# Multi-batch cross-attention followed by a block-quantised gated feed-forward layer

A Trainium2 kernel in raw Bass, and a series of changes to it. Each change is traced through the code, then its result is given.

The kernel computes, per batch, a layernorm, a 16-head cross-attention with additive bias and mask, and an output projection with residual. A gated feed-forward layer then runs over ROWS tiles of 128 rows, with activations and weights rounded in blocks of 16. Each engine has its own instruction stream: TensorE does matmuls and transposes into PSUM, VectorE adds bias and takes row extremes and block maxima, ScalarE evaluates activations and evacuates PSUM, GpSimd does SBUF products, and SP issues loads and stores. Attention runs 32 software-pipelined steps per batch with a ring of 14 probability slots and three stack slots; the feed-forward loop works on several row tiles per step, with buffers alternating by `par`. Order between engines comes from counting semaphores, raised mostly by `then_inc` and awaited by `wait_ge`.

## The inputs

The reference program's inputs, by name, type and shape:

~~~text
x: float32 [8, 512, 256]
ctx_1024: float32 [8, 512, 256]
fside_1xSxS2_0: float32 [1, 512, 512]
mask_BxS2_bk0: bool [8, 512]
L0_xattn_in_proj_w: float32 [768, 256]
L0_xattn_in_proj_b: float32 [768]
L0_xattn_out_proj_w: float32 [256, 256]
L0_xattn_out_proj_b: float32 [256]
L0_ffn_w_gate: float32 [704, 256]
L0_ffn_w_up: float32 [704, 256]
L0_ffn_w_down: float32 [256, 704]
~~~

## The kernel

This version passes the check below. Parts that the changes do not touch are left out, as marked.

~~~python
from contextlib import ExitStack
import concourse.bass as bass
from concourse import mybir
P = 128
F32 = mybir.dt.float32
F32R = mybir.dt.float32r
U32 = mybir.dt.uint32
U8 = mybir.dt.uint8
ALU = mybir.AluOpType
ACT = mybir.ActivationFunctionType
AX = mybir.AxisListType
H, D = 16, 16
BLOCK = 16
MASKED = -(2.0 ** 100)
BIG = 3.0e38
LN_EPS = 1e-5
MIN_SCALE = 1e-12
MAGIC = 1.5 * 2.0 ** 22
PULL = 31.0 * 2.0 ** 17
TIE_DOWN = 1.0 + 2.0 ** -22
def xattn_ffn(nc, x, ctx, bias, mask, w_in, b_in, w_out, b_out, w_gate, w_up, w_down, out):
    B, S, E = x.shape
    I = w_gate.shape[0]
    NT = S // P
    EC = E // P
    SC = S // P
    ROWS = B * NT
    IC = -(-I // P)
    ILAST = I - (IC - 1) * P
    NXB, NHB = E // BLOCK, I // BLOCK
    SCALE = float(D) ** -0.5
    assert (S, E, EC, NT) == (512, 256, 2, 4) and 2 * I <= 3 * 512
    N_OCT = 2 * B
    STEPS = 16
    TILES = 2 * STEPS
    T_LAG = 4
    V_LAG = 8
    RING = 14
    VW = D + 1
# ... lines 40 to 44 left out
    with cx:
        def sb(name, shape, dt=F32):
            return cx.enter_context(nc.sbuf_tensor(name, shape, dt))
        def sem(name):
            return cx.enter_context(nc.semaphore(name))
# ... lines 50 to 57 left out
        def cut(*shape):
            n = 1
            for s in shape:
                n *= s
            a = att[:, used[0]:used[0] + n]
            used[0] += n
            assert used[0] <= att.shape[1], used[0]
            names = "abcd"[:len(shape)]
            if len(shape) == 1:
                return a
            return a.rearrange(f"p ({' '.join(names)}) -> p {' '.join(names)}",
                               **{k: s for k, s in zip(names[1:], shape[1:])})
# ... lines 70 to 109 left out
        SLOTS = 3
        stack = sb("stack", [P, SLOTS, 2, 3, S], F32R)
        planes = nc.dram_tensor("qk_planes", [8, 2, 3, D, S], F32, kind="Internal").ap()
        GU = 2 * I
        w_gu_high = stack[:, (2 * N_OCT - 3) % SLOTS, :, :, :].rearrange("p x k s -> p (x k s)")[:, 0:EC * GU].rearrange("p (c n) -> p c n", c=EC)
        w_gu_low = sb("w_gu_low", [P, EC, GU], F32R)
        WPC = 512
        PIECES = 3 * IC // 2
# ... lines 118 to 123 left out
        def wq(z):
            return w_slot[:, (0, 1, 2, 4)[z % 6], :] if z % 6 < 4 else w_slot2[:, z % 6 - 4, :]
        def wt(z):
            return w_slot[:, 5 if z % 2 and z >= 3 else 3, :]
# ... lines 128 to 132 left out
        def loads_of(z):
            return sum(32 if p[0] < 2 and p[1] == IC - 2 else 16 for p in map(piece_rows, range(z % 6, z + 1, 6)))
        def lows_of(z):
            return sum(1 for i in range(z) if piece_rows(i)[0] < 2)
        used[0] = at_bias
        f_xc = cut(E)
        f_xn = cut(2, E)
        f_xy = cut(2, E)
        f_xa = cut(E)
        f_xt = cut(E)
        f_xq = cut(2, E)
        f_s = cut(2, NHB + NXB)
        f_r = cut(NHB + NXB)
        assert used[0] <= at_xn
        used[0] = 0
        f_xqT_high, f_xqT_low = (q_hl[:, i, :].rearrange("p (a c t) -> p a c t", a=2, c=EC) for i in range(2))
        f_sil = cut(2, I)
        f_h = cut(I)
        f_hy = cut(2, I)
        f_ha = cut(I)
        f_hu = cut(I)
        f_hq = cut(2, IC * P)
        f_hqT = cut(2, IC, P)
        f_out = cut(2, E)
        assert used[0] <= at_bias
        psum = cx.enter_context(nc.psum_tensor("psum", [P, 8, 512], F32))
        ps_score, ps_O = psum[:, 0:3, :], psum[:, 6, :]
        ps_T = (psum[:, 3, :], psum[:, 7, :])
        M0, M1 = psum[:, 4, :], psum[:, 5, :]
        DRAIN_T = [psum[:, (0, 2, 1)[i % 3], :] for i in range(8)]
        ps_gu = psum[:, 0:3, :].rearrange("p b n -> p (b n)")
        ps_x, ps_h = psum[:, 3, :], psum[:, 4:6, :].rearrange("p b n -> p (b n)")
        ps_y, ps_am = psum[:, 6, :].rearrange("p (i n) -> p i n", i=2), psum[:, 7, 0:NHB + NXB]
        x0_in, xnext_in, xrest_in, x2_in, w_in_sem, w_out_sem, ctx_in, mask_in, small_in = (
            sem(n) for n in ("x0_in", "xnext_in", "xrest_in", "x2_in", "w_in", "w_out", "ctx_in", "mask_in", "small_in"))
        bias_in = [sem(f"bias_in{t}") for t in range(NT)]
        waited = sem("waited")
        const_step, ident_ready = sem("const_step"), sem("ident_ready")
        bq_ready, vv_zero = sem("bq_ready"), sem("vv_zero")
        wT_ready, wT_taken = sem("wT_ready"), sem("wT_taken")
        woT_ready, woT_taken = sem("woT_ready"), sem("woT_taken")
        score_ready, biased = sem("score_ready"), sem("biased")
        less_pool, less_act = sem("less_pool"), sem("less_act")
        T_ready, exp_ready = sem("T_ready"), sem("exp_ready")
        pv_ready, O_taken = sem("pv_ready"), sem("O_taken")
        ot_ready, inv_ready, ot_taken = sem("ot_ready"), sem("inv_ready"), sem("ot_taken")
# ... lines 179 to 218 left out
        def wait(eng, s, value):
            if isinstance(value, int) and value <= 0:
                return
            eng.wait_ge(s, value)
        def batches(eng, body):
            for b in range(B):
                body(b)
        def plain(eng):
            eng.sem_inc(waited, 1)
        def is_first(b):
            return b == 0
        def is_last(b):
            return b == B - 1
        def has_next2(b):
            return b + 2 < B
# ... lines 234 to 236 left out
        def exists(n):
            return 0 <= n < N_OCT
        def parts(s):
            return s // 8, s % 2, (s % 8) // 2
        def by_act(n, s, r):
            return r == 1 and (s % 4 != 0 or (n >= N_OCT - 3))
# ... lines 243 to 249 left out
        SCORE_BANK = [j % 3 for j in range(2 * TILES - 1)] + [1]
        def back_of(j):
            return next(d for d in range(1, 8) if SCORE_BANK[(j - d) % (2 * TILES)] == SCORE_BANK[j])
        WEIGHTS_AT = {8: (0, M0), 10: (1, M0), 12: (2, M0), 16: (3, M1), 21: (4, M0), 23: (5, M0), 25: (6, M0), 28: (7, M1),
                      31: (8, M0)}
        WEIGHT_BEGIN = [(B - 2, 16), (B - 2, 20), (B - 2, 24), (B - 1, 1), (B - 1, 4), (B - 1, 7), (B - 1, 11), (B - 1, 14), (B - 1, 18)]
        def pieces_at(b, S_, later):
            return [z for z in range(PIECES) if WEIGHT_BEGIN[z] == (b, S_ - later)]
        def row_tiles(n):
            return range(-2, 6), (6, ROWS - 2), range(ROWS - 2, ROWS + 4)
        def ffn_head(step, *iterations):
            for n in iterations:
                step(n, n % 2)
        def ffn_loop(eng, step, start=-2):
            first, (lo, hi), last = row_tiles(0)
            for n in first:
                if n >= start:
                    step(n, n % 2)
            UNROLL = 6
            assert lo % UNROLL == 0 and (hi - lo) % UNROLL == 0
            with eng.Fori(lo // UNROLL, hi // UNROLL) as group:
                for i in range(UNROLL):
                    step(group * UNROLL + i, i % 2)
            for n in last:
                step(n, n % 2)
        def live(m):
            return not isinstance(m, int) or 0 <= m < ROWS
        def one(m):
            return bass.ds(m, 1)
        def blocks(a):
            return a.rearrange("p (n k) -> p n k", k=BLOCK)
        def spread(a, n):
            return a.unsqueeze(2).to_broadcast([P, n, BLOCK])
# ... lines 283 to 289 left out
        def stacked_count(quad):
            return 64 * (quad // SLOTS + 1) + (320 if quad % SLOTS == 0 else 0)
        @block.sync
        def _(sp):
            sp.dma_start(x1[:, 0:NT, :], x_v[:, 0:NT, :]).then_inc(x0_in, 16)
            sp.dma_start(ctx_n[:, :, :], ctx_v[:, 0]).then_inc(ctx_in, 16)
            w_in_v = w_in.rearrange("(c p) e -> p c e", p=P)
            sp.dma_start(w_nat[:, 0:4, :], w_in_v[:, 0:4, :]).then_inc(w_in_sem, 16)
            with nc.allow_non_contiguous_dma(reason="biases, 4 bytes a row"):
                sp.dma_start(b_qk[:, :], b_in[0:2 * E].rearrange("(c p) -> p c", p=P)).then_inc(small_in, 16)
            sp.dma_start(bv_bc, b_in[2 * E:3 * E].rearrange("(o e) -> o e", o=1).to_broadcast([P, E])).then_inc(small_in, 16)
            sp.dma_start(bo_bc, b_out.rearrange("(o e) -> o e", o=1).to_broadcast([P, E])).then_inc(small_in, 16)
            sp.dma_start(mask_u8[:, :], mask[0:1, :].to_broadcast([P, S])).then_inc(mask_in, 16)
            for tt in range(NT):
                sp.dma_start(bias_m[:, tt, :], bias_v[:, tt, :]).then_inc(bias_in[tt], 16)
            sp.dma_start(w_nat[:, 4:6, :], w_in_v[:, 4:6, :]).then_inc(w_out_sem, 16)
            sp.dma_start(w_nat[:, 6:8, :], w_out.rearrange("(c p) e -> p c e", p=P)).then_inc(w_out_sem, 16)
            def weights_in(pieces):
                for z in pieces:
# ... lines 309 to 312 left out
                    if g < 2:
# ... lines 314 to 316 left out
                        if full < 2:
                            sp.dma_start(dst[0:ILAST, 1, :], w[(IC - 1) * P:I, :]).then_inc(g_in[z % 6], 16)
                    else:
                        cols = min(2 * P, I - m * P)
# ... lines 321 to 326 left out
            def planes_q(m):
                planes_of(m, 0, q_hl, (q_high, q_low), q_plane, ((0, 1), (2,)))
            def planes_k(m):
                planes_of(m, 1, k_hl, (k_high, k_low), k_plane, ((0, 2), (1,)))
# ... lines 331 to 336 left out
            def stack_octet(m):
                wait(sp, q_plane, 48 * (m + 1))
                wait(sp, k_plane, 48 * (m + 1))
                for h in range(2):
                    wait(sp, score_ready, STEPS * (2 * m + h - SLOTS + 1))
                    for qk in range(2):
                        stack_quad(m, h, qk)
            def planes_free(m):
                for h in range(2):
                    sp.wait_ge(stacked[(2 * m + h) % SLOTS], stacked_count(2 * m + h))
            def ctx_of(bp):
                sp.dma_start(ctx_n[:, :, :], ctx_v[:, one(bp)].rearrange("p o t e -> p (o t) e")).then_inc(ctx_in, 16)
            sp.dma_start(x1[:, NT:2 * NT, :], x_v[:, NT:2 * NT, :]).then_inc(xnext_in, 16)
            sp.wait_ge(k_high, 1)
            sp.wait_ge(stack_zero, 1)
            first_rows(sp, 1, 0, (0, 2))
            sp.wait_ge(q_high, 1)
# ... lines 354 to 364 left out
            planes_q(1)
            sp.dma_start(x1[:, 2 * NT:3 * NT, :], x_v[:, 2 * NT:3 * NT, :]).then_inc(x2_in, 16)
            def bias_again(b, tt):
                sp.wait_ge(biased, b * 2 * TILES + TILES + 2 * (8 + 2 * tt + 2))
                sp.dma_start(bias_m[:, tt, :], bias_v[:, tt, :]).then_inc(bias_in[tt], 16)
            def body(b):
                last = is_last(b)
                planes_k(2 * b + 1)
                if last:
                    sp.wait_ge(k_low, N_OCT)
                    weights_in(range(5, 6))
                stack_octet(2 * b + 1)
                if not last:
                    wait(sp, maskneg_ready, b + 1)
                    sp.dma_start(mask_u8[:, :], mask[one(b + 1), :].to_broadcast([P, S])).then_inc(mask_in, 16)
                if is_first(b):
                    sp.dma_start(x1[:, 3 * NT:ROWS, :], x_v[:, 3 * NT:ROWS, :]).then_inc(xrest_in, 16)
                if not last:
                    planes_free(2 * b + 1)
                    planes_q(2 * b + 2)
                    sp.wait_ge(tc_ready, 2 * b + 4)
                    if has_next2(b):
                        ctx_of(b + 2)
                    else:
                        weights_in(range(3))
                    planes_k(2 * b + 2)
                    stack_octet(2 * b + 2)
# ... lines 392 to 403 left out
            batches(sp, body)
            def step(n, par):
                m = n - 4
                if live(m):
                    wait(sp, fout_ready, m + 1)
                    plain(sp)
                    sp.dma_start(out_v[:, one(m), :].rearrange("p o e -> p (o e)"), f_out[:, par, :]).then_inc(stored[par], 16)
            ffn_loop(sp, step)
            for par in range(2):
                sp.wait_ge(stored[par], 16 * (ROWS // 2))
        @block.gpsimd
        def _(pool):
# ... lines 416 to 421 left out
            def rstd_of(bp):
                pool.wait_ge(meanvar_ready, 4 * (bp + 1))
                pool.tensor_tensor(var_eps[:, :], mean_var[:, :, 1], eps_t[:, :], ALU.add).then_inc(vareps_step, 1)
                pool.wait_ge(vareps_step, bp + 1)
                pool.tensor_tensor(rstd[:, :], var_eps[:, :], neg_half[:, :], ALU.pow).then_inc(rstd_ready, 1)
            def rstd2_of(b):
                pool.wait_ge(meanvar2_ready, 4 * (b + 1))
                pool.tensor_tensor(var_eps2[:, :], mean_var_b[:, :, 1], eps_t[:, :], ALU.add).then_inc(vareps2_step, 1)
                pool.wait_ge(vareps2_step, b + 1)
                pool.tensor_tensor(rstd2[:, bass.ds(b * NT, NT)], var_eps2[:, :], neg_half[:, :], ALU.pow).then_inc(rstd2_ready, 1)
                pool.wait_ge(rstd2_ready, b + 1)
            def add_bo(bp, half):
                pool.wait_ge(xn_ready, 4 * (bp + 1))
                rows = x1[:, bass.ds(bp * NT + 2 * half, 2), :]
                pool.tensor_tensor(rows, rows, bo_bc.unsqueeze(1).to_broadcast([P, 2, E]), ALU.add).then_inc(xbo_ready, 1)
            def low_q(m):
                pool.wait_ge(q_high, m + 1)
                pool.tensor_tensor(ql, q32, qh.bitcast(F32), ALU.subtract).then_inc(q_low, 1)
            def low_k(m):
                pool.wait_ge(k_high, m + 1)
                pool.tensor_tensor(kl, k32, kh.bitcast(F32), ALU.subtract).then_inc(k_low, 1)
            def bias_of(b, tt):
                pool.wait_ge(maskneg_ready, b + 1)
                pool.wait_ge(bias_in[tt], 16 * (b + 1))
                pool.tensor_tensor(bias_m[:, tt, :], bias_m[:, tt, :], mask_neg, ALU.add).then_inc(bias_ready, 1)
            def move_v(b):
# ... lines 448 to 450 left out
                bv = bv_bc[:, P:2 * P].rearrange("p (h d) -> p h d", d=D)
                pool.tensor_tensor(dst, v_hold, bv.unsqueeze(1).to_broadcast([P, SC, 8, D]), ALU.add).then_inc(v_moved, 1)
            def less_max(n, s, r):
                slot = (TILES * n + 2 * s + r) % RING
                pool.wait_ge(biased, TILES * n + 2 * s + r + 1)
                pool.tensor_tensor(prob[:, slot, :], prob[:, slot, :], neg_max[:, slot:slot + 1].to_broadcast([P, S]),
                                   ALU.subtract).then_inc(less_pool, 1)
            def weights_scale(z):
                pool.wait_ge(gw_max, z + 1)
                wait(pool, gw_q, z - 3)
                pool.tensor_scalar(w_s[:, z % 4, :], w_am[:, z % 4, :], -1.0 / 6.0, -MIN_SCALE, ALU.mult, ALU.min)
                pool.tensor_scalar(w_r[:, z % 4, :], w_am[:, z % 4, :], TIE_DOWN / 6.0, MIN_SCALE, ALU.mult, ALU.max).then_inc(gw_scaled, 1)
            def weights_piece(z):
                y = wq(z).rearrange("p (n k) -> p n k", k=BLOCK)
                pool.wait_ge(gw_y, z + 1)
                pool.tensor_tensor(y, y, w_s[:, z % 4, :].unsqueeze(2).to_broadcast([P, WPC // BLOCK, BLOCK]), ALU.mult).then_inc(gw_q, 1)
            pool.memset(stack[:, 0, :, :, :].bitcast(F32), 0.0).then_inc(stack_zero, 1)
            rstd_of(0)
            pool.memset(vv, 0.0).then_inc(const_step, 1)
            pool.wait_ge(const_step, 4)
            for o in range(EC):
                pool.memset(vv[:, o, :, 0:8 * VW].rearrange("p c (h m) -> p c h m", m=VW)[:, :, :, D:VW], 1.0).then_inc(vv_zero, 1)
            low_k(0)
            low_q(0)
            for tt in range(NT):
                bias_of(0, tt)
            pool.wait_ge(small_in, 48)
            for half in range(2):
                add_bo(0, half)
            def body(b):
                first, last = is_first(b), is_last(b)
                for S_ in range(2 * STEPS):
                    n, o, s = place(b, S_)
                    for r in range(2):
                        if not by_act(n, s, r):
                            less_max(n, s, r)
                    if S_ == 2 and first:
                        rstd_of(1)
                    if S_ == 5 and first:
                        low_q(1)
                    if S_ == (6 if first else 1):
                        low_k(2 * b + 1)
                    if S_ in (1, 3) and not first:
                        bias_of(b, 2 + S_ // 2)
                    if S_ in (6, 7) and first:
                        add_bo(1, S_ - 6)
                    if S_ == 9:
                        move_v(b)
                    if S_ == (19 if first else 10) and has_next2(b):
                        rstd_of(b + 2)
# ... lines 501 to 508 left out
                    if S_ == 29 and not last:
                        low_q(2 * b + 3)
                    if S_ in (29, 31) and not last:
                        bias_of(b + 1, (S_ - 29) // 2)
                    for z in pieces_at(b, S_, 1):
                        weights_scale(z)
                    for z in pieces_at(b, S_, 5):
                        weights_piece(z)
            batches(pool, body)
            rstd2_of(B - 1)
            def step(n, par):
                m = n - 2
                if not live(m):
                    return
                pool.wait_ge(fhd_ready, m + 1)
                if isinstance(m, int) and m == 0:
                    pool.wait_ge(fgu_ready, 1)
                    pool.memset(f_hq[:, :, I:IC * P], 0.0)
                wait(pool, fhT_ready, m - 1)
                pool.tensor_tensor(blocks(f_hq[:, par, 0:I]), blocks(f_hu), spread(f_s[:, 1 - par, 0:NHB], NHB),
                                   ALU.mult).then_inc(fhq_ready, 1)
            ffn_loop(pool, step)
        @block.scalar
        def _(act):
            def maskneg(b):
                act.wait_ge(mask_in, 16 * (b + 1))
                wait(act, bias_ready, 4 * b)
                act.activation(mask_neg, mask_u8[:, :], ACT.Copy, scale=MASKED).then_inc(maskneg_ready, 1)
            def take_tx(bp, i, src):
                act.wait_ge(tx_ready, 2 * bp + i + 1)
                act.activation(xnT[:, i, :], src, ACT.Copy).then_inc(tx_taken, 1)
# ... lines 540 to 562 left out
            def take_weights(z, bank):
# ... lines 564 to 570 left out
                elif m < IC - 2:
                    act.activation(w_dnT[:, m:m + 2, :], src, ACT.Copy).then_inc(gwT_taken, 1)
                else:
                    act.activation(w_dnT[:, m, :], src[:, 0, :], ACT.Copy)
                    act.activation(w_dnT[0:ILAST, m + 1, :], src[0:ILAST, 1, :], ACT.Copy).then_inc(gwT_taken, 1)
            def exp_tile(n, s, r):
                u, (h, kk, tt) = s // 4, parts(s)
# ... lines 578 to 582 left out
            def less_max(n, s, r):
                slot = (TILES * n + 2 * s + r) % RING
                act.wait_ge(biased, TILES * n + 2 * s + r + 1)
                act.activation(prob[:, slot, :], prob[:, slot, :], ACT.Identity, bias=neg_max[:, slot:slot + 1],
                               scale=-1.0).then_inc(less_act, 1)
            for i in range(2):
                take_tc(0, i, psum[:, 4 + i, :])
            act.wait_ge(wT_ready, 2)
            act.activation(w_inT[:, 1, 0:2 * E], psum[:, 1, :], ACT.Copy).then_inc(wT_taken, 1)
            for i in range(2):
                take_tx(0, i, (psum[:, 3, :], psum[:, 7, :])[i])
# ... lines 594 to 597 left out
            act.wait_ge(k_low, 1)
            act.wait_ge(stack_zero, 1)
            first_rows(act, 1, 1, (1,))
            act.wait_ge(q_low, 1)
            first_rows(act, 0, 1, (2,))
            act.wait_ge(woT_ready, 1)
            act.activation(w_inT[:, :, 2 * E:3 * E], psum[:, 1, :].rearrange("p (c e) -> p c e", c=EC), ACT.Copy).then_inc(woT_taken, 1)
            act.wait_ge(woT_ready, 2)
            act.activation(w_outT.rearrange("p c e -> p (c e)"), psum[:, 3, :], ACT.Copy).then_inc(woT_taken, 1)
            take_q(1, 1, M0)
            def step(b, S_):
                first, last = is_first(b), is_last(b)
                drain = b == B
                if S_ % 8 == 0:
                    n, o, s = place(b, S_ - 16)
                    if exists(n):
                        take_O(n, s // 8)
                n, o, s = place(b, S_ - T_LAG)
                late = exists(n)
                if late:
                    exp_tile(n, s, 0)
                if not drain:
                    if S_ == 0:
                        take_k(2 * b + 1, 1, M1)
                    if S_ in (6, 7) and not last:
                        take_tx(b + 1, S_ - 6, M0)
                    if S_ == 10 and not last:
                        take_tc(b + 1, 0, M1)
                    if S_ == 12 and not last:
                        take_q(2 * b + 2, 0, M0)
                    if S_ == 14 and not last:
                        take_tc(b + 1, 1, M0)
                    if S_ == 15 and not first:
                        take_oT(2 * b - 1, 1, M0)
                    if S_ == 16 and not last:
                        take_k(2 * b + 2, 0, M1)
                    if S_ == 18 and not last:
                        maskneg(b + 1)
                    if S_ == 28 and not last:
                        take_q(2 * b + 3, 1, M0)
                    if S_ == 30:
                        take_oT(2 * b, 0, M0)
                if last and S_ - 1 in WEIGHTS_AT:
                    take_weights(*WEIGHTS_AT[S_ - 1])
                for z in pieces_at(b, S_, 3):
                    weights_abs(z)
                if drain and S_ == 0:
                    take_weights(*WEIGHTS_AT[31])
                m, o, s1 = place(b, S_ - 1)
                if exists(m) and by_act(m, s1, 1):
                    less_max(m, s1, 1)
                if late:
                    exp_tile(n, s, 1)
# ... lines 651 to 716 left out
        def _(dve):
            def layernorm_stats(bp, tiles):
                for tt in tiles:
                    dve.bn_stats(stats[:, tt, :], x1[:, one(bp * NT + tt), :].rearrange("p o e -> p (o e)")).then_inc(stats_step, 1)
                if NT - 1 not in tiles:
                    return
                wait(dve, rstd_ready, bp)
                for tt in range(NT):
                    dve.wait_ge(stats_step, bp * NT + tt + 1)
                    dve.bn_aggr(mean_var[:, tt, :], stats[:, tt, :]).then_inc(meanvar_ready, 1)
            def layernorm_apply(bp, tiles):
                dve.wait_ge(rstd_ready, bp + 1)
                dve.wait_ge(meanvar_ready, 4 * bp + 4)
                wait(dve, tx_ready, 2 * bp)
                for tt in tiles:
                    dve.tensor_scalar(xn[:, tt, :], x1[:, one(bp * NT + tt), :].rearrange("p o e -> p (o e)"), mean_var[:, tt, 0:1],
                                      rstd[:, tt:tt + 1], ALU.subtract, ALU.mult).then_inc(xn_ready, 1)
            def high_q(m):
                dve.wait_ge(q_taken, m + 1)
                wait(dve, q_plane, 48 * m)
                dve.tensor_copy(qh, q32).then_inc(q_high, 1)
            def high_k(m):
                dve.wait_ge(k_taken, m + 1)
                wait(dve, k_plane, 48 * m)
                dve.tensor_copy(kh, k32).then_inc(k_high, 1)
# ... lines 742 to 750 left out
            def normalise(m, o, h, src):
                quad = 2 * m + h
                dve.wait_ge(ot_ready, quad + 1)
                v = src.rearrange("p (t j m) -> p t j m", t=NT, j=4)
                dve.reciprocal(inv_sum[:, :, :], v[:, :, :, D]).then_inc(inv_ready, 1)
                dve.wait_ge(inv_ready, quad + 1)
                col = o * P + h * 4 * D
                dve.tensor_tensor(O_n[:, :, col:col + 4 * D].rearrange("p t (j d) -> p t j d", d=D), v[:, :, :, 0:D],
                                  inv_sum[:, :, :].unsqueeze(3).to_broadcast([P, NT, 4, D]), ALU.mult).then_inc(ot_taken, 1)
            def take_out(b, i, src):
                dve.wait_ge(o_ready, 2 * b + i + 1)
                dve.wait_ge(xbo_ready, 2 * (b + 1))
                rows = x1[:, bass.ds(b * NT + 2 * i, 2), :].rearrange("p t e -> p (t e)")
                dve.tensor_tensor(rows, src, rows, ALU.add).then_inc(o_taken, 1)
            def out_stats(b, i):
                dve.wait_ge(o_taken, 2 * b + i + 1)
                for s in range(2):
                    dve.bn_stats(stats2[:, s, :], x1[:, one(b * NT + 2 * i + s), :].rearrange("p o e -> p (o e)")).then_inc(stats2_step, 1)
                if i == 0:
                    wait(dve, rstd2_ready, b)
# ... lines 771 to 773 left out
                if i == 1:
                    dve.wait_ge(meanvar2_ready, 4 * (b + 1))
                    dve.tensor_scalar(neg_mean2[:, bass.ds(b * NT, NT)], mean_var_b[:, :, 0], -1.0, None, ALU.mult).then_inc(mv2_copied, 1)
            def weights_low(z, bank):
                g, m = piece_rows(z)
# ... lines 779 to 784 left out
            def weights_max(z):
                dve.wait_ge(g_in[z % 6], loads_of(z))
                wait(dve, gw_scaled, z - 3)
                dve.tensor_reduce(w_am[:, z % 4, :], wq(z).rearrange("p (n k) -> p n k", k=BLOCK), op=ALU.max, axis=AX.X,
                                  apply_absolute_value=True).then_inc(gw_max, 1)
            def weights_over(z):
                v = wq(z).rearrange("p (n k) -> p n k", k=BLOCK)
                dve.wait_ge(gw_scaled, z + 1)
                dve.reciprocal(w_r[:, z % 4, :], w_r[:, z % 4, :]).then_inc(gw_rec, 1)
                dve.wait_ge(gw_rec, z + 1)
                dve.tensor_tensor(v, v, w_r[:, z % 4, :].unsqueeze(2).to_broadcast([P, WPC // BLOCK, BLOCK]), ALU.mult).then_inc(gw_mul, 1)
            def weights_round(z):
                y = wq(z)
                dve.wait_ge(gw_abs, z + 1)
                dve.scalar_tensor_tensor(y, wt(z), MAGIC, y, ALU.max, ALU.add).then_inc(gw_up, 1)
                dve.wait_ge(gw_up, z + 1)
                dve.scalar_tensor_tensor(y, wt(z), MAGIC, y, ALU.max, ALU.subtract).then_inc(gw_y, 1)
            dve.wait_ge(ident_ready, 1)
            dve.tensor_scalar(neg_ident[:, :], ident[:, :], -1.0, None, ALU.mult).then_inc(neg_ident_ready, 1)
            dve.wait_ge(x0_in, 16)
            layernorm_stats(0, (0, 1, 2, 3))
            layernorm_apply(0, (0, 1, 2, 3))
            dve.wait_ge(small_in, 48)
            dve.tensor_scalar(b_q4[:, :], b_qk[:, 0:EC], SCALE, None, ALU.mult).then_inc(bq_ready, 1)
            dve.wait_ge(wT_ready, 1)
            dve.tensor_copy(w_inT[:, 0, 0:2 * E], psum[:, 0, :]).then_inc(wT_taken, 1)
            high_k(0)
            high_q(0)
            dve.memset(stack[:, 1:SLOTS, :, :, :].bitcast(F32), 0.0).then_inc(stack_zero2, 1)
            dve.wait_ge(vv_zero, 2)
            def less_scores(b, S_, r):
                n, o, s = place(b, S_)
                h, kk, tt = parts(s)
                t = TILES * n + 2 * s + r
                slot = (TILES * n + 2 * s + r) % RING
                dve.wait_ge(score_ready, t + 1)
                if o == 0 and s < 8:
                    dve.wait_ge(bias_ready, 4 * b + tt + 1)
                wait(dve, T_ready, t - RING + 1)
                dve.tensor_tensor_reduce(out=prob[:, slot, :], in0=ps_score[:, SCORE_BANK[2 * S_ + r], :], in1=bias_m[:, tt, :], scale=-1.0,
                                         scalar=BIG, op0=ALU.add, op1=ALU.min,
                                         accum_out=neg_max[:, slot:slot + 1]).then_inc(biased, 1)
            def body(b):
                first, last = is_first(b), is_last(b)
                for S_ in range(2 * STEPS):
                    less_scores(b, S_, 0)
                    if S_ == 5 and first:
                        dve.wait_ge(stacked[0], stacked_count(0))
                        high_q(1)
                    if S_ == (6 if first else 1):
                        high_k(2 * b + 1)
                    if S_ == 3 and not first:
                        normalise(2 * b - 1, 1, 0, M1)
                    if S_ in (4, 8):
                        take_v(b, S_ // 4 - 1, (M0, M1)[S_ // 4 - 1])
                    if S_ == 11 and not first:
                        normalise(2 * b - 1, 1, 1, M1)
                    if S_ == 13 and not last:
                        high_q(2 * b + 2)
# ... lines 844 to 849 left out
                    if S_ == 29 and not last:
                        high_q(2 * b + 3)
                    less_scores(b, S_, 1)
                    if first and S_ == 1:
                        dve.wait_ge(xnext_in, 16)
                        layernorm_stats(1, (0, 1, 2, 3))
                    if first and S_ == 4:
                        layernorm_apply(1, (0, 1, 2, 3))
                    if has_next2(b):
                        stats_at, apply_at = ((15, 16, 17, 18), (21, 22)) if first else ((5, 6, 7, 9), (14, 15))
                        if b < 2 and S_ == stats_at[0]:
                            dve.wait_ge((x2_in, xrest_in)[b], 16)
                        if S_ in stats_at:
                            layernorm_stats(b + 2, [stats_at.index(S_)])
                        if S_ in apply_at:
                            i = 2 * apply_at.index(S_)
                            layernorm_apply(b + 2, (i, i + 1))
                    if S_ in (21, 25) and not first:
                        out_stats(b - 1, S_ // 25)
                    if last:
                        if S_ - 1 in WEIGHTS_AT:
                            weights_low(*WEIGHTS_AT[S_ - 1])
                    for z in pieces_at(b, S_, 0):
                        weights_max(z)
                    for z in pieces_at(b, S_, 2):
                        weights_over(z)
                    for z in pieces_at(b, S_, 4):
                        weights_round(z)
            batches(dve, body)
            def step(n, par):
                mx, mt, mh, m2, mo = n + 2, n + 1, n - 1, n - 2, n - 4
                lo = 0 if live(mh) else NHB
                hi = NHB + NXB if live(mx) else NHB
                if live(mh):
                    dve.wait_ge(fgu_ready, mh + 1)
                    dve.wait_ge(fsil_ready, mh + 1)
                    wait(dve, fhy_ready, mh)
                    dve.tensor_tensor(f_h, f_sil[:, 1 - par, :], ps_gu[:, I:2 * I], ALU.mult).then_inc(fh_ready, 1)
                if live(mt):
                    dve.wait_ge(fxa_ready, mt + 1)
                    dve.scalar_tensor_tensor(f_xt, f_xa, MAGIC, f_xy[:, 1 - par, :], ALU.max, ALU.add).then_inc(fxu_ready, 1)
                if live(mx):
                    dve.wait_ge(fxn_ready, mx + 1)
                    dve.tensor_reduce(ps_am[:, NHB:NHB + NXB], blocks(f_xn[:, par, :]), op=ALU.max, axis=AX.X,
                                      apply_absolute_value=True).then_inc(fxm_ready, 1)
                if live(mt):
                    dve.wait_ge(fxu_ready, mt + 1)
                    dve.scalar_tensor_tensor(f_xt, f_xa, MAGIC, f_xt, ALU.max, ALU.subtract).then_inc(fxd_ready, 1)
                if live(mh):
                    dve.wait_ge(fh_ready, mh + 1)
                    dve.tensor_reduce(ps_am[:, 0:NHB], blocks(f_h), op=ALU.max, axis=AX.X, apply_absolute_value=True).then_inc(fhm_ready, 1)
                if live(mt):
                    dve.wait_ge(fxd_ready, mt + 1)
                    wait(dve, fxT_ready, mt - 1)
                    dve.tensor_tensor(blocks(f_xq[:, 1 - par, :]), blocks(f_xt), spread(f_s[:, 1 - par, NHB:NHB + NXB], NXB),
                                      ALU.mult).then_inc(fxq_ready, 1)
                if live(mo):
                    dve.wait_ge(fdn_ready, mo + 1)
                    if not (isinstance(mo, int) and mo < 2):
                        dve.wait_ge(stored[par], 8 * (mo - par))
                    dve.tensor_tensor(f_out[:, par, :], ps_y[:, par, :], x1[:, one(mo), :].rearrange("p o e -> p (o e)"),
                                      ALU.add).then_inc(fout_ready, 1)
                if lo < hi:
                    if live(mx):
                        dve.wait_ge(fxm_ready, mx + 1)
                        wait(dve, fxq_ready, mx - 1)
                    if live(mh):
                        dve.wait_ge(fhm_ready, mh + 1)
                        wait(dve, fhq_ready, mh - 1)
                    dve.tensor_scalar(f_s[:, par, lo:hi], ps_am[:, lo:hi], -1.0 / 6.0, -MIN_SCALE, ALU.mult, ALU.min)
                    dve.tensor_scalar(f_r[:, lo:hi], ps_am[:, lo:hi], TIE_DOWN / 6.0, MIN_SCALE, ALU.mult, ALU.max).then_inc(fsr_ready, 1)
                    dve.wait_ge(fsr_ready, n + 3)
                    dve.reciprocal(f_r[:, lo:hi], f_r[:, lo:hi]).then_inc(fr_ready, 1)
                if live(m2):
                    dve.wait_ge(fha_ready, m2 + 1)
                    wait(dve, fhq_ready, m2)
                    dve.scalar_tensor_tensor(f_hu, f_ha, MAGIC, f_hy[:, par, :], ALU.max, ALU.add).then_inc(fhu_ready, 1)
                if live(mx):
                    dve.wait_ge(fr_ready, n + 3)
                    wait(dve, fxu_ready, mx)
                    wait(dve, fxa_ready, mx)
                    dve.tensor_tensor(blocks(f_xy[:, par, :]), blocks(f_xn[:, par, :]), spread(f_r[:, NHB:NHB + NXB], NXB),
                                      ALU.mult).then_inc(fxy_ready, 1)
                if live(m2):
                    dve.wait_ge(fhu_ready, m2 + 1)
                    dve.scalar_tensor_tensor(f_hu, f_ha, MAGIC, f_hu, ALU.max, ALU.subtract).then_inc(fhd_ready, 1)
                if live(mh):
                    dve.wait_ge(fr_ready, n + 3)
                    wait(dve, fha_ready, mh - 1)
                    dve.tensor_tensor(blocks(f_hy[:, 1 - par, :]), blocks(f_h), spread(f_r[:, 0:NHB], NHB), ALU.mult).then_inc(fhy_ready, 1)
            dve.wait_ge(exp_ready, TILES * N_OCT - 2 * T_LAG)
            weights_low(*WEIGHTS_AT[31])
# ... lines 942 to 950 left out
        def _(pe):
            def transposes(out_, in_):
                return pe.transpose(out_, in_, ident[:, :])
# ... lines 954 to 983 left out
            def make_oT(m, o, bank):
                pe.wait_ge(ot_taken, 2 * m + 2)
                for tt in range(NT):
                    last = transposes(bank[:, tt * P:(tt + 1) * P], O_n[:, tt, o * P:(o + 1) * P])
                last.then_inc(oT_ready, 1)
            def make_out(i, piece, bank):
                x, c = piece // 2, piece % 2
                tt = 2 * i + x
                last = pe.matmul(bank[:, x * E:(x + 1) * E], oT[:, c, tt * P:(tt + 1) * P], w_outT[:, c, :],
                                 start=c == 0, stop=c == EC - 1)
                if piece == 3:
                    last.then_inc(o_ready, 1)
# ... lines 996 to 1009 left out
            def weights_free(z):
                pe.wait_ge(gwT_taken, z + 1)
                wait(pe, gw_low, lows_of(z + 1))
            def scores(b, S_, r):
# ... lines 1014 to 1017 left out
                if s % 8 == 0 and r == 0:
                    pe.wait_ge(stacked[quad % SLOTS], stacked_count(quad))
                wait(pe, biased, b * 2 * TILES + j - back_of(j) + 1)
                pe.matmul(ps_score[:, SCORE_BANK[j], :], stack[:, quad % SLOTS, kk, r, tt * P:(tt + 1) * P],
                          stack[:, quad % SLOTS, kk, 2, :], start=True, stop=True).then_inc(score_ready, 1)
            def transpose_tile(b, S_, r):
                n, o, s = place(b, S_ - T_LAG)
# ... lines 1025 to 1225 left out
            def ffn_step(n, par):
                m = n - 3
                if live(m):
                    if isinstance(m, int) and m == 0:
                        pe.wait_ge(o_taken, 2 * B)
                    pe.wait_ge(fhq_ready, m + 1)
                    wait(pe, fhT_taken, m)
                    for c in range(IC):
# ... lines 1234 to 1249 left out
                if live(m):
                    pe.wait_ge(fxq_ready, m + 1)
                    wait(pe, fxlow_ready, m)
                    for c in range(EC):
                        last = pe.matmul(ps_x[:, c * P:(c + 1) * P], f_xq[:, 1 - par, c * P:(c + 1) * P], ident[:, :],
                                         start=c == 0, stop=False, is_transpose=True, skip_group_check=True)
                    last.then_inc(fxT_ready, 1)
                def down(m, chunks):
                    for c in chunks:
                        last = pe.matmul(ps_y[:, 1 - par, :], f_hqT[:, 1 - par, c, :], w_dnT[:, c, :],
                                         start=c == 0, stop=c == IC - 1)
                    return last
                if live(n - 3):
                    pe.wait_ge(fhT_taken, n - 2)
                    wait(pe, fout_ready, n - 3)
                    down(n - 3, range(0, IC // 2))
                if live(m):
                    pe.wait_ge(fxT_taken, m + 1)
                    pe.matmul(ps_x[:, 0:E], neg_ident[:, :], f_xqT_high[:, 1 - par, :, :], start=False, stop=True,
                              skip_group_check=True).then_inc(fxlow_made, 1)
                if live(n - 3):
                    down(n - 3, range(IC // 2, IC)).then_inc(fdn_ready, 1)
            batches(pe, body)
            for S_ in range(T_LAG):
# ... lines 1274 to 1280 left out
                    make_ot(4 * B - 2, M1)
            ffn_head(ffn_step, -1)
            for S_ in range(T_LAG, V_LAG):
                values(B, S_)
            pe.wait_ge(ot_taken, 4 * B - 1)
            make_ot(4 * B - 1, M1)
            weights_free(PIECES - 1)
            ffn_head(ffn_step, 0)
            make_oT(N_OCT - 1, 1, M0)
            pe.wait_ge(oT_taken, N_OCT)
            for i in range(2):
                for piece in range(4):
                    make_out(i, piece, (M0, M1)[i])
            ffn_loop(pe, ffn_step, 1)
_INS = ['x', 'ctx_1024', 'fside_1xSxS2_0', 'mask_BxS2_bk0', 'L0_xattn_in_proj_w', 'L0_xattn_in_proj_b',
        'L0_xattn_out_proj_w', 'L0_xattn_out_proj_b', 'L0_ffn_w_gate', 'L0_ffn_w_up', 'L0_ffn_w_down']
def kernel(**inputs):
    import numpy as _np
    import concourse.bacc as _bacc
    from concourse import mybir as _mybir
    from concourse.bass_utils import run_bass_kernel_spmd as _run
    nc = _bacc.Bacc("TRN2", target_bir_lowering=False, num_devices=1)
    arrays, args = {}, []
    for name in _INS:
        a = _np.ascontiguousarray(inputs[name])
        arrays[f"in_{name}_dram"] = a
        args.append(nc.dram_tensor(f"in_{name}_dram", a.shape, _mybir.dt.from_np(a.dtype), kind="ExternalInput").ap())
    shape = inputs['x'].shape
    args.append(nc.dram_tensor("out_0_dram", shape, _mybir.dt.float32, kind="ExternalOutput").ap())
    xattn_ffn(nc, *args)
    r = _run(nc, [arrays], core_ids=[0])
    return r.results[0]["out_0_dram"]
~~~

## The check

Each version is built for the chip and then run in the instruction-level simulator with its race detector on. The run must end, and the outputs must be finite and agree with the reference within bounds. A version can fail by a data race (a PSUM bank conflict among them), a semaphore race, a deadlock, NaN or inf, wrong values, a read of memory that it has not written, or a refusal by the build. The simulator fills memory that was never written with NaN and refuses most reads of bytes that still belong to an earlier tile.

## Change 1, to the kernel above

~~~diff
--- before.py
+++ after.py
@@ -141,6 +141,7 @@
         f_xa = cut(E)
         f_xt = cut(E)
         f_xq = cut(2, E)
+        f_am = cut(NHB + NXB)
         f_s = cut(2, NHB + NXB)
         f_r = cut(NHB + NXB)
         assert used[0] <= at_xn
@@ -162,11 +163,11 @@
         DRAIN_T = [psum[:, (0, 2, 1)[i % 3], :] for i in range(8)]
         ps_gu = psum[:, 0:3, :].rearrange("p b n -> p (b n)")
         ps_x, ps_h = psum[:, 3, :], psum[:, 4:6, :].rearrange("p b n -> p (b n)")
-        ps_y, ps_am = psum[:, 6, :].rearrange("p (i n) -> p i n", i=2), psum[:, 7, 0:NHB + NXB]
+        ps_y = psum[:, 6, :].rearrange("p (i n) -> p i n", i=2)
         x0_in, xnext_in, xrest_in, x2_in, w_in_sem, w_out_sem, ctx_in, mask_in, small_in = (
             sem(n) for n in ("x0_in", "xnext_in", "xrest_in", "x2_in", "w_in", "w_out", "ctx_in", "mask_in", "small_in"))
         bias_in = [sem(f"bias_in{t}") for t in range(NT)]
-        waited = sem("waited")
+        waited, waited_pool = sem("waited"), sem("waited_pool")
         const_step, ident_ready = sem("const_step"), sem("ident_ready")
         bq_ready, vv_zero = sem("bq_ready"), sem("vv_zero")
         wT_ready, wT_taken = sem("wT_ready"), sem("wT_taken")
@@ -515,8 +516,25 @@
                     for z in pieces_at(b, S_, 5):
                         weights_piece(z)
             batches(pool, body)
-            rstd2_of(B - 1)
             def step(n, par):
+                mx, mt, mh = n + 2, n + 1, n - 1
+                lo = 0 if live(mh) else NHB
+                hi = NHB + NXB if live(mx) else NHB
+                if live(mt):
+                    pool.wait_ge(fxd_ready, mt + 1)
+                    wait(pool, fxT_ready, mt - 1)
+                    pool.tensor_tensor(blocks(f_xq[:, 1 - par, :]), blocks(f_xt), spread(f_s[:, 1 - par, NHB:NHB + NXB], NXB),
+                                       ALU.mult).then_inc(fxq_ready, 1)
+                if lo < hi:
+                    if live(mx):
+                        pool.wait_ge(fxm_ready, mx + 1)
+                        wait(pool, fxy_ready, mx)
+                    if live(mh):
+                        pool.wait_ge(fhm_ready, mh + 1)
+                        wait(pool, fhy_ready, mh)
+                    pool.sem_inc(waited_pool, 1)
+                    pool.tensor_scalar(f_s[:, par, lo:hi], f_am[:, lo:hi], -1.0 / 6.0, -MIN_SCALE, ALU.mult, ALU.min)
+                    pool.tensor_scalar(f_r[:, lo:hi], f_am[:, lo:hi], TIE_DOWN / 6.0, MIN_SCALE, ALU.mult, ALU.max).then_inc(fsr_ready, 1)
                 m = n - 2
                 if not live(m):
                     return
@@ -527,7 +545,10 @@
                 wait(pool, fhT_ready, m - 1)
                 pool.tensor_tensor(blocks(f_hq[:, par, 0:I]), blocks(f_hu), spread(f_s[:, 1 - par, 0:NHB], NHB),
                                    ALU.mult).then_inc(fhq_ready, 1)
-            ffn_loop(pool, step)
+            for n in range(-2, 2):
+                step(n, n % 2)
+            rstd2_of(B - 1)
+            ffn_loop(pool, step, 2)
         @block.scalar
         def _(act):
             def maskneg(b):
@@ -887,43 +908,31 @@
                     dve.tensor_tensor(f_h, f_sil[:, 1 - par, :], ps_gu[:, I:2 * I], ALU.mult).then_inc(fh_ready, 1)
                 if live(mt):
                     dve.wait_ge(fxa_ready, mt + 1)
+                    wait(dve, fxq_ready, mt)
                     dve.scalar_tensor_tensor(f_xt, f_xa, MAGIC, f_xy[:, 1 - par, :], ALU.max, ALU.add).then_inc(fxu_ready, 1)
                 if live(mx):
                     dve.wait_ge(fxn_ready, mx + 1)
-                    dve.tensor_reduce(ps_am[:, NHB:NHB + NXB], blocks(f_xn[:, par, :]), op=ALU.max, axis=AX.X,
+                    dve.tensor_reduce(f_am[:, NHB:NHB + NXB], blocks(f_xn[:, par, :]), op=ALU.max, axis=AX.X,
                                       apply_absolute_value=True).then_inc(fxm_ready, 1)
                 if live(mt):
                     dve.wait_ge(fxu_ready, mt + 1)
                     dve.scalar_tensor_tensor(f_xt, f_xa, MAGIC, f_xt, ALU.max, ALU.subtract).then_inc(fxd_ready, 1)
                 if live(mh):
                     dve.wait_ge(fh_ready, mh + 1)
-                    dve.tensor_reduce(ps_am[:, 0:NHB], blocks(f_h), op=ALU.max, axis=AX.X, apply_absolute_value=True).then_inc(fhm_ready, 1)
-                if live(mt):
-                    dve.wait_ge(fxd_ready, mt + 1)
-                    wait(dve, fxT_ready, mt - 1)
-                    dve.tensor_tensor(blocks(f_xq[:, 1 - par, :]), blocks(f_xt), spread(f_s[:, 1 - par, NHB:NHB + NXB], NXB),
-                                      ALU.mult).then_inc(fxq_ready, 1)
+                    dve.tensor_reduce(f_am[:, 0:NHB], blocks(f_h), op=ALU.max, axis=AX.X, apply_absolute_value=True).then_inc(fhm_ready, 1)
                 if live(mo):
                     dve.wait_ge(fdn_ready, mo + 1)
                     if not (isinstance(mo, int) and mo < 2):
                         dve.wait_ge(stored[par], 8 * (mo - par))
                     dve.tensor_tensor(f_out[:, par, :], ps_y[:, par, :], x1[:, one(mo), :].rearrange("p o e -> p (o e)"),
                                       ALU.add).then_inc(fout_ready, 1)
-                if lo < hi:
-                    if live(mx):
-                        dve.wait_ge(fxm_ready, mx + 1)
-                        wait(dve, fxq_ready, mx - 1)
-                    if live(mh):
-                        dve.wait_ge(fhm_ready, mh + 1)
-                        wait(dve, fhq_ready, mh - 1)
-                    dve.tensor_scalar(f_s[:, par, lo:hi], ps_am[:, lo:hi], -1.0 / 6.0, -MIN_SCALE, ALU.mult, ALU.min)
-                    dve.tensor_scalar(f_r[:, lo:hi], ps_am[:, lo:hi], TIE_DOWN / 6.0, MIN_SCALE, ALU.mult, ALU.max).then_inc(fsr_ready, 1)
-                    dve.wait_ge(fsr_ready, n + 3)
-                    dve.reciprocal(f_r[:, lo:hi], f_r[:, lo:hi]).then_inc(fr_ready, 1)
                 if live(m2):
                     dve.wait_ge(fha_ready, m2 + 1)
                     wait(dve, fhq_ready, m2)
                     dve.scalar_tensor_tensor(f_hu, f_ha, MAGIC, f_hy[:, par, :], ALU.max, ALU.add).then_inc(fhu_ready, 1)
+                if lo < hi:
+                    dve.wait_ge(fsr_ready, n + 3)
+                    dve.reciprocal(f_r[:, lo:hi], f_r[:, lo:hi]).then_inc(fr_ready, 1)
                 if live(mx):
                     dve.wait_ge(fr_ready, n + 3)
                     wait(dve, fxu_ready, mx)
~~~

The change moves the f_xq product and the f_s and f_r scales from VectorE to GpSimd, puts the block maxima in SBUF f_am, and runs rstd2_of(B - 1) after four FFN steps. Two things are to be checked: whether each overwrite of an f_s half is ordered after the f_hq product that reads it, and whether GpSimd's first four steps can finish without rstd2_ready reaching B.

In step n the `f_hq` product reads `f_s[:, 1 - par, 0:NHB]`; one step later `par` has flipped and the scales write that half. The first product runs at n = 2 for tile 0, reads half 1 and raises `fhq_ready` to 1. At n = 3, `par` is 1 and `lo` is 0, so `pool.tensor_scalar(f_s[:, par, lo:hi], ...)` writes the same columns. Its step asks for `fxd_ready` 5, `fxT_ready` 3, `fxm_ready` 6, `fxy_ready` 5, `fhm_ready` 3 and `fhy_ready` 2. VectorE raises the last of these before its own `wait(dve, fhq_ready, m2)` of step 3, and `fxT_ready` 3 counts x tiles 0 to 2. Nothing orders the write after the read.

By the Trainium skill's page "GPSIMD Engine Reference", each core finishes its share of one instruction before the next, so a chip's bytes are safe; the race detector requires a wait or an explicit drain.

Steps -2 to 1 ask at most for `fxm_ready` 4, `fxd_ready` 3 and `fhm_ready` 1, all about batch 0's tiles 0 to 3. None names `rstd2_ready`, and VectorE's largest printed request of it is B - 1. The fault is the unordered overwrite of `f_s`.

Verdict: it fails with a data race.

Result: the version failed with a data race.

~~~text
RaceCondition: Single-core race (core 0)
WRITE(att) without proper synchronization with prior op READ(att) which is Pool instruction #484, but this WRITE is only synchronized with Pool instructions through #482.
Prior Instruction I-1662 :  PL TensorTensor out=[dt.float32@att_set+4928:[[29888, 128], [1, 704]]] in=[dt.float32@att_set+4224:[[29888, 128], [1, 704]], dt.float32@att_set+17784:[[29888, 128], [1, 44], [0, 16]]] op=AluOpType.mult  update:S[fhq_ready]++1
[cut]
~~~

## Change 2, to the kernel above

~~~diff
--- before.py
+++ after.py
@@ -828,10 +828,10 @@
                 first, last = is_first(b), is_last(b)
                 for S_ in range(2 * STEPS):
                     less_scores(b, S_, 0)
-                    if S_ == 5 and first:
+                    if S_ == 2 and first:
                         dve.wait_ge(stacked[0], stacked_count(0))
                         high_q(1)
-                    if S_ == (6 if first else 1):
+                    if S_ == (3 if first else 1):
                         high_k(2 * b + 1)
                     if S_ == 3 and not first:
                         normalise(2 * b - 1, 1, 0, M1)
@@ -856,9 +856,9 @@
                     if first and S_ == 4:
                         layernorm_apply(1, (0, 1, 2, 3))
                     if has_next2(b):
-                        stats_at, apply_at = ((15, 16, 17, 18), (21, 22)) if first else ((5, 6, 7, 9), (14, 15))
-                        if b < 2 and S_ == stats_at[0]:
-                            dve.wait_ge((x2_in, xrest_in)[b], 16)
+                        stats_at, apply_at = ((14, 15, 16, 17), (20, 21)) if first else ((5, 6, 7, 9), (14, 15))
+                        if first and S_ == stats_at[0]:
+                            dve.wait_ge(xrest_in, 16)
                         if S_ in stats_at:
                             layernorm_stats(b + 2, [stats_at.index(S_)])
                         if S_ in apply_at:
@@ -876,6 +876,10 @@
                     for z in pieces_at(b, S_, 4):
                         weights_round(z)
             batches(dve, body)
+            def blocks(a):
+                return a.rearrange("p (n k) -> p n k", k=BLOCK)
+            def spread(a, n):
+                return a.unsqueeze(2).to_broadcast([P, n, BLOCK])
             def step(n, par):
                 mx, mt, mh, m2, mo = n + 2, n + 1, n - 1, n - 2, n - 4
                 lo = 0 if live(mh) else NHB
~~~

The change runs VectorE's high_q(1) and high_k(1) three steps earlier, shifts the first batch's layernorm slots by one, rewrites the wait before them, and redefines blocks and spread locally. Two things are to be checked: whether the x1 rows that layernorm_stats(2) reads have landed when it runs, and whether the waits in high_q(1) and high_k(1) can be met at steps 2 and 3.

`layernorm_stats(2)` reads x1 row tiles 8 to 11, loaded by SP ahead of its `def body(b)`; the load that raises `xrest_in` follows inside batch 0. Both copies span 128 partitions. By the Trainium skill's page "DMA: Bandwidth & Descriptors", such a copy uses all 16 engines, and each engine's increment lands only after every earlier write from it. `dve.wait_ge(xrest_in, 16)` at step 14 therefore proves both loads, and covers row tiles 12 onward, which VectorE reads from batch 1 on. SP is not held by step 14: `stack_octet(1)` asks `score_ready` for 16, reached by the scores of step 7, and its plane counts of 96 follow `low_q(1)` and `low_k(1)`, at GpSimd's steps 5 and 6.

At step 2 `stacked_count(0)` is 64 + 320 = 384. TensorE asks `stacked[0]` for the same 384 before the score that `less_scores(0, 0, 0)` awaits, so it is already met. `q_taken` 2 comes from `take_q(1, 1, M0)`, ahead of ScalarE's steps. `k_taken` 2 comes from `take_k(2 * b + 1, 1, M1)` at `S_ == 0`, a line without a `first` condition; in later batches `high_k` waits for it at step 1. The plane waits ask 48, octet 0 alone, and `high_k(1)` still follows the `stacked[0]` wait. The shifted `layernorm_apply(2, ...)` at step 20 asks `rstd_ready` for 3, raised by `rstd_of(2)` at GpSimd's step 19, which asks `meanvar_ready` for 12, reached at VectorE's step 17.

Verdict: it passes the check.

Result: the version passed the check.

## Change 3, to the kernel above

~~~diff
--- before.py
+++ after.py
@@ -141,6 +141,7 @@
         f_xa = cut(E)
         f_xt = cut(E)
         f_xq = cut(2, E)
+        f_am = cut(NHB + NXB)
         f_s = cut(2, NHB + NXB)
         f_r = cut(NHB + NXB)
         assert used[0] <= at_xn
@@ -162,7 +163,7 @@
         DRAIN_T = [psum[:, (0, 2, 1)[i % 3], :] for i in range(8)]
         ps_gu = psum[:, 0:3, :].rearrange("p b n -> p (b n)")
         ps_x, ps_h = psum[:, 3, :], psum[:, 4:6, :].rearrange("p b n -> p (b n)")
-        ps_y, ps_am = psum[:, 6, :].rearrange("p (i n) -> p i n", i=2), psum[:, 7, 0:NHB + NXB]
+        ps_y = psum[:, 6, :].rearrange("p (i n) -> p i n", i=2)
         x0_in, xnext_in, xrest_in, x2_in, w_in_sem, w_out_sem, ctx_in, mask_in, small_in = (
             sem(n) for n in ("x0_in", "xnext_in", "xrest_in", "x2_in", "w_in", "w_out", "ctx_in", "mask_in", "small_in"))
         bias_in = [sem(f"bias_in{t}") for t in range(NT)]
@@ -515,8 +516,24 @@
                     for z in pieces_at(b, S_, 5):
                         weights_piece(z)
             batches(pool, body)
-            rstd2_of(B - 1)
             def step(n, par):
+                mx, mt, mh = n + 2, n + 1, n - 1
+                lo = 0 if live(mh) else NHB
+                hi = NHB + NXB if live(mx) else NHB
+                if live(mt):
+                    pool.wait_ge(fxd_ready, mt + 1)
+                    wait(pool, fxT_ready, mt - 1)
+                    pool.tensor_tensor(blocks(f_xq[:, 1 - par, :]), blocks(f_xt), spread(f_s[:, 1 - par, NHB:NHB + NXB], NXB),
+                                       ALU.mult).then_inc(fxq_ready, 1)
+                if lo < hi:
+                    if live(mx):
+                        pool.wait_ge(fxm_ready, mx + 1)
+                        wait(pool, fxy_ready, mx)
+                    if live(mh):
+                        pool.wait_ge(fhm_ready, mh + 1)
+                        wait(pool, fhy_ready, mh)
+                    pool.tensor_scalar(f_s[:, par, lo:hi], f_am[:, lo:hi], -1.0 / 6.0, -MIN_SCALE, ALU.mult, ALU.min)
+                    pool.tensor_scalar(f_r[:, lo:hi], f_am[:, lo:hi], TIE_DOWN / 6.0, MIN_SCALE, ALU.mult, ALU.max).then_inc(fsr_ready, 1)
                 m = n - 2
                 if not live(m):
                     return
@@ -887,43 +904,31 @@
                     dve.tensor_tensor(f_h, f_sil[:, 1 - par, :], ps_gu[:, I:2 * I], ALU.mult).then_inc(fh_ready, 1)
                 if live(mt):
                     dve.wait_ge(fxa_ready, mt + 1)
+                    wait(dve, fxq_ready, mt)
                     dve.scalar_tensor_tensor(f_xt, f_xa, MAGIC, f_xy[:, 1 - par, :], ALU.max, ALU.add).then_inc(fxu_ready, 1)
                 if live(mx):
                     dve.wait_ge(fxn_ready, mx + 1)
-                    dve.tensor_reduce(ps_am[:, NHB:NHB + NXB], blocks(f_xn[:, par, :]), op=ALU.max, axis=AX.X,
+                    dve.tensor_reduce(f_am[:, NHB:NHB + NXB], blocks(f_xn[:, par, :]), op=ALU.max, axis=AX.X,
                                       apply_absolute_value=True).then_inc(fxm_ready, 1)
                 if live(mt):
                     dve.wait_ge(fxu_ready, mt + 1)
                     dve.scalar_tensor_tensor(f_xt, f_xa, MAGIC, f_xt, ALU.max, ALU.subtract).then_inc(fxd_ready, 1)
                 if live(mh):
                     dve.wait_ge(fh_ready, mh + 1)
-                    dve.tensor_reduce(ps_am[:, 0:NHB], blocks(f_h), op=ALU.max, axis=AX.X, apply_absolute_value=True).then_inc(fhm_ready, 1)
-                if live(mt):
-                    dve.wait_ge(fxd_ready, mt + 1)
-                    wait(dve, fxT_ready, mt - 1)
-                    dve.tensor_tensor(blocks(f_xq[:, 1 - par, :]), blocks(f_xt), spread(f_s[:, 1 - par, NHB:NHB + NXB], NXB),
-                                      ALU.mult).then_inc(fxq_ready, 1)
+                    dve.tensor_reduce(f_am[:, 0:NHB], blocks(f_h), op=ALU.max, axis=AX.X, apply_absolute_value=True).then_inc(fhm_ready, 1)
                 if live(mo):
                     dve.wait_ge(fdn_ready, mo + 1)
                     if not (isinstance(mo, int) and mo < 2):
                         dve.wait_ge(stored[par], 8 * (mo - par))
                     dve.tensor_tensor(f_out[:, par, :], ps_y[:, par, :], x1[:, one(mo), :].rearrange("p o e -> p (o e)"),
                                       ALU.add).then_inc(fout_ready, 1)
-                if lo < hi:
-                    if live(mx):
-                        dve.wait_ge(fxm_ready, mx + 1)
-                        wait(dve, fxq_ready, mx - 1)
-                    if live(mh):
-                        dve.wait_ge(fhm_ready, mh + 1)
-                        wait(dve, fhq_ready, mh - 1)
-                    dve.tensor_scalar(f_s[:, par, lo:hi], ps_am[:, lo:hi], -1.0 / 6.0, -MIN_SCALE, ALU.mult, ALU.min)
-                    dve.tensor_scalar(f_r[:, lo:hi], ps_am[:, lo:hi], TIE_DOWN / 6.0, MIN_SCALE, ALU.mult, ALU.max).then_inc(fsr_ready, 1)
-                    dve.wait_ge(fsr_ready, n + 3)
-                    dve.reciprocal(f_r[:, lo:hi], f_r[:, lo:hi]).then_inc(fr_ready, 1)
                 if live(m2):
                     dve.wait_ge(fha_ready, m2 + 1)
                     wait(dve, fhq_ready, m2)
                     dve.scalar_tensor_tensor(f_hu, f_ha, MAGIC, f_hy[:, par, :], ALU.max, ALU.add).then_inc(fhu_ready, 1)
+                if lo < hi:
+                    dve.wait_ge(fsr_ready, n + 3)
+                    dve.reciprocal(f_r[:, lo:hi], f_r[:, lo:hi]).then_inc(fr_ready, 1)
                 if live(mx):
                     dve.wait_ge(fr_ready, n + 3)
                     wait(dve, fxu_ready, mx)
~~~

The change moves the f_xq product and the f_s and f_r scales from VectorE to GpSimd, keeps the block maxima in SBUF f_am, and drops the rstd2_of(B - 1) call before the FFN loop. Two things are to be checked: whether rstd2 and rstd2_ready still cover the last batch, and whether each overwrite of an f_s half is ordered after the f_hq product that reads it.

`rstd2_of(B - 1)` was the call that filled the last four columns of `rstd2` and brought `rstd2_ready` to B. With it removed, no printed line does either, so the last batch is uncovered. Its first tile, 4B - 4, enters a GpSimd step as `mx` at n = 4B - 6. Since x1 holds rows past `3 * NT`, B is above 3 and that step is 10 or later.

An earlier step breaks first. At n = 2 the `f_hq` product of tile 0 reads `f_s[:, 1 - par, 0:NHB]`, half 1, and raises only `fhq_ready`. At n = 3, `par` is 1, `mh` is 2 and `lo` is 0, and the first `pool.tensor_scalar` overwrites that half. The waits before it name `fxd_ready`, `fxT_ready`, `fxm_ready`, `fxy_ready`, `fhm_ready` and `fhy_ready`. VectorE's `wait(dve, fhq_ready, m2)` in step 3 stands behind the instructions that raise VectorE's counts, and `fxT_ready` 3 counts x tiles 0 to 2, so no printed path carries the product's completion back.

A core of GpSimd serves the same 16 partitions in both instructions, one after the other, so a chip's bytes survive. The race detector still finds the write to `f_s` unordered.

Verdict: it fails with a data race.

Result: the version failed with a data race.

~~~text
RaceCondition: Single-core race (core 0)
WRITE(att) without proper synchronization with prior op READ(att) which is Pool instruction #482, but this WRITE is only synchronized with Pool instructions through #480.
Prior Instruction I-1652 :  PL TensorTensor out=[dt.float32@att_set+4928:[[29888, 128], [1, 704]]] in=[dt.float32@att_set+4224:[[29888, 128], [1, 704]], dt.float32@att_set+17784:[[29888, 128], [1, 44], [0, 16]]] op=AluOpType.mult  update:S[fhq_ready]++1
[cut]
~~~

## Change 4, to the kernel above

~~~diff
--- before.py
+++ after.py
@@ -377,9 +377,6 @@
                 if not last:
                     wait(sp, maskneg_ready, b + 1)
                     sp.dma_start(mask_u8[:, :], mask[one(b + 1), :].to_broadcast([P, S])).then_inc(mask_in, 16)
-                if is_first(b):
-                    sp.dma_start(x1[:, 3 * NT:ROWS, :], x_v[:, 3 * NT:ROWS, :]).then_inc(xrest_in, 16)
-                if not last:
                     planes_free(2 * b + 1)
                     planes_q(2 * b + 2)
                     sp.wait_ge(tc_ready, 2 * b + 4)
@@ -466,6 +463,7 @@
                 pool.tensor_tensor(y, y, w_s[:, z % 4, :].unsqueeze(2).to_broadcast([P, WPC // BLOCK, BLOCK]), ALU.mult).then_inc(gw_q, 1)
             pool.memset(stack[:, 0, :, :, :].bitcast(F32), 0.0).then_inc(stack_zero, 1)
             rstd_of(0)
+            pool.memset(stack[:, 1:SLOTS, :, :, :].bitcast(F32), 0.0).then_inc(stack_zero, 1)
             pool.memset(vv, 0.0).then_inc(const_step, 1)
             pool.wait_ge(const_step, 4)
             for o in range(EC):
@@ -486,9 +484,8 @@
                             less_max(n, s, r)
                     if S_ == 2 and first:
                         rstd_of(1)
-                    if S_ == 5 and first:
                         low_q(1)
-                    if S_ == (6 if first else 1):
+                    if S_ == (3 if first else 1):
                         low_k(2 * b + 1)
                     if S_ in (1, 3) and not first:
                         bias_of(b, 2 + S_ // 2)
~~~

The change removes the sync queue's x1[:, 3 * NT:ROWS, :] load, adds a GpSimd memset of stack slots 1 onward, and moves low_q(1) and low_k(1) to steps 2 and 3. Two things are to be checked: whether those x1 rows are still filled and xrest_in still reaches 16, and whether the new memset is ordered against every other write to those stack slots.

The printed x1 loads that stay cover `0:NT`, `NT:2 * NT` and `2 * NT:3 * NT`. The removed one filled `3 * NT:ROWS` and raised `xrest_in`, and no printed line replaces it. VectorE asks `xrest_in` for 16 in batch 1 at step 5, before `layernorm_stats(3)`, and would stay there. That is a fault, but it lies a whole batch after the stack is cleared.

GpSimd's new `pool.memset(stack[:, 1:SLOTS, :, :, :].bitcast(F32), 0.0)` follows `rstd_of(0)` and raises `stack_zero` to 2. VectorE still runs its own memset over the same `stack[:, 1:SLOTS, :, :, :]`, ahead of its `body`. Before that, VectorE has waited for `rstd_ready` 1 in `layernorm_apply(0, ...)`, which the instruction just before the new memset raises. It asks `vv_zero` for 2 only after its memset, and no printed VectorE line waits for `stack_zero`. The printed waits on `stack_zero`, on SP and ScalarE, ask for 1, which the slot 0 memset gives.

So the two engines write slots 1 and 2 with no order between them. Both write 0.0, yet the overlap of `stack` is a write against a write that the race detector refuses.

Verdict: it fails with a data race.

Result: the version failed with a data race.

~~~text
RaceCondition: Single-core race (core 0)
WRITE(stack) without proper synchronization with prior op WRITE(stack) which is Pool instruction #13, but this WRITE is only synchronized with Pool instructions through #12.
Prior Instruction I-667 :  PL Memset out=[dt.float32@stack_set+3072:[[9216, 128], [1, 6144]]] mode=Const constant=0  update:S[stack_zero]++1
Current Instruction I-4433 : DVE Memset out=[dt.float32@stack_set+3072:[[9216, 128], [1, 6144]]] mode=Const constant=0  update:S[stack_zero2]++1
~~~
